# Per-token second-layer bias term reworked: four routing tiles packed into one strip transpose and multiplied by row-tiled bias matmuls, with more expert loads held back

A Trainium2 kernel in raw Bass, reviewed for correctness before it was run.

## The reference

~~~python
import numpy as np
import jax
import jax.numpy as jnp
def _softmax(x, axis=-1):
    return jax.nn.softmax(x, axis=axis)
def _gelu(x):
    return jax.nn.gelu(x, approximate=True)
def _silu(x):
    return jax.nn.silu(x)
def _sigmoid(x):
    return jax.nn.sigmoid(x)
def _layernorm(x, axis=-1, eps=1e-05):
    m = jnp.mean(x, axis=axis, keepdims=True)
    v = jnp.var(x, axis=axis, keepdims=True)
    return (x - m) / jnp.sqrt(v + eps)
def _scatter_add(tgt, idx, src, axis=0):
    return tgt.at[idx].add(src)
def _segment_sum(src, seg, n):
    return jax.ops.segment_sum(src, seg, n)
kernel_name = 'mk_audio_tower_d1_tok_audfeat768_r4_5dee88'
def setup_inputs(seed: int=0):
    np.random.seed(seed)
    _w = jnp.asarray
    def _rec_inputs():
        import jax
        import jax.numpy as jnp
        _rk = jax.random.key(seed)
        x = -0.000253961 + 1 * jax.random.normal(jax.random.fold_in(_rk, 1), (64, 90, 250), jnp.float32)
        return x
    x = _rec_inputs()
    def _L0_tok_setup():
        import jax, jax.numpy as jnp
        import numpy as np
        CHANNELS = 90
        PATCH = 16
        EMBED = 192
        key = jax.random.key(seed)
        k_x, k_w, k_b = jax.random.split(key, 3)
        in_feat = CHANNELS * PATCH
        x = jax.random.normal(k_x, (128, CHANNELS, 512), dtype=jnp.float32)
        bound = 1.0 / np.sqrt(in_feat)
        W = jax.random.uniform(k_w, (EMBED, in_feat), dtype=jnp.float32, minval=-bound, maxval=bound)
        b = jax.random.uniform(k_b, (EMBED,), dtype=jnp.float32, minval=-bound, maxval=bound)
        return {'x': x, 'W': W, 'b': b}
    _L0_tok_all = _L0_tok_setup()
    _L0_tok_in = {k: v for k, v in _L0_tok_all.items() if k in ('W', 'b')}
    del _L0_tok_all
    def _L0_attn_setup():
        import math
        import jax, jax.numpy as jnp
        import numpy as np
        B, N, D_IN, D_OUT = (8, 512, 192, 192)
        key = jax.random.key(seed)
        k1, k2, k3 = jax.random.split(key, 3)
        x = jax.random.normal(k1, (B, N, D_IN), dtype=jnp.float32)
        W_qkv = jax.random.normal(k2, (D_IN, 3 * D_OUT), dtype=jnp.float32) * (1.0 / math.sqrt(D_IN))
        b_qkv = jax.random.normal(k3, (3 * D_OUT,), dtype=jnp.float32) * 0.02
        return {'x': x, 'W_qkv': W_qkv, 'b_qkv': b_qkv}
    _L0_attn_all = _L0_attn_setup()
    _L0_attn_in = {k: v for k, v in _L0_attn_all.items() if k in ('W_qkv', 'b_qkv')}
    del _L0_attn_all
    def _L0_ffn_setup():
        import jax, jax.numpy as jnp
        import numpy as np
        E = 16
        K = 4
        H = 192
        I = 384
        LIMIT = 7.0
        ALPHA = 1.702
        EPS = 1e-05
        def rmsnorm(x, scale):
            xf = x.astype(jnp.float32)
            inv = jax.lax.rsqrt(jnp.mean(xf * xf, axis=-1, keepdims=True) + EPS)
            return (xf * inv).astype(x.dtype) * scale
        def swiglu(x, limit=LIMIT, alpha=ALPHA):
            x_glu = x[..., ::2]
            x_lin = x[..., 1::2]
            x_glu = jnp.minimum(x_glu, limit)
            x_lin = jnp.clip(x_lin, -limit, limit)
            return x_glu * jax.nn.sigmoid(alpha * x_glu) * (x_lin + 1.0)
        key = jax.random.key(seed)
        ks = jax.random.split(key, 7)
        s = 0.02
        return {'x': jax.random.normal(ks[0], (2, 256, H), dtype=jnp.float32), 'norm_scale': jnp.ones((H,), dtype=jnp.float32), 'gate_w': jax.random.normal(ks[1], (E, H), dtype=jnp.float32) * s, 'gate_b': jnp.zeros((E,), dtype=jnp.float32), 'mlp1_w': jax.random.normal(ks[2], (E, 2 * I, H), dtype=jnp.float32) * s, 'mlp1_b': jax.random.normal(ks[3], (E, 2 * I), dtype=jnp.float32) * s, 'mlp2_w': jax.random.normal(ks[4], (E, H, I), dtype=jnp.float32) * s, 'mlp2_b': jax.random.normal(ks[5], (E, H), dtype=jnp.float32) * s}
    _L0_ffn_all = _L0_ffn_setup()
    _L0_ffn_in = {k: v for k, v in _L0_ffn_all.items() if k in ('norm_scale', 'gate_w', 'gate_b', 'mlp1_w', 'mlp1_b', 'mlp2_w', 'mlp2_b')}
    del _L0_ffn_all
    return {'x': x, 'L0_tok_W': _L0_tok_in['W'], 'L0_tok_b': _L0_tok_in['b'], 'L0_attn_W_qkv': _L0_attn_in['W_qkv'], 'L0_attn_b_qkv': _L0_attn_in['b_qkv'], 'L0_ffn_norm_scale': _L0_ffn_in['norm_scale'], 'L0_ffn_gate_w': _L0_ffn_in['gate_w'], 'L0_ffn_gate_b': _L0_ffn_in['gate_b'], 'L0_ffn_mlp1_w': _L0_ffn_in['mlp1_w'], 'L0_ffn_mlp1_b': _L0_ffn_in['mlp1_b'], 'L0_ffn_mlp2_w': _L0_ffn_in['mlp2_w'], 'L0_ffn_mlp2_b': _L0_ffn_in['mlp2_b']}
def reference(x, L0_tok_W, L0_tok_b, L0_attn_W_qkv, L0_attn_b_qkv, L0_ffn_norm_scale, L0_ffn_gate_w, L0_ffn_gate_b, L0_ffn_mlp1_w, L0_ffn_mlp1_b, L0_ffn_mlp2_w, L0_ffn_mlp2_b):
    import jax
    import jax.numpy as jnp
    def _L0_tok_ref(x, W, b):
        import jax, jax.numpy as jnp
        import numpy as np
        CHANNELS = 90
        PATCH = 16
        EMBED = 192
        B, C, T = x.shape
        n = T // PATCH
        patches = x[:, :, :n * PATCH].reshape(B, C, n, PATCH)
        patches = patches.transpose(0, 2, 1, 3).reshape(B, n, C * PATCH)
        return jnp.einsum('bnf,ef->bne', patches, W) + b
    def _L0_attn_ref(x, W_qkv, b_qkv):
        import math
        import jax, jax.numpy as jnp
        import numpy as np
        B, N, D_IN, D_OUT = (8, 512, 192, 192)
        d_out = D_OUT
        qkv = jnp.einsum('bnd,de->bne', x, W_qkv) + b_qkv
        q = qkv[:, :, :d_out]
        k = qkv[:, :, d_out:2 * d_out]
        v = qkv[:, :, 2 * d_out:3 * d_out]
        scale = 1.0 / math.sqrt(d_out)
        scores = jnp.einsum('bqd,bkd->bqk', q, k) * scale
        attn = jax.nn.softmax(scores, axis=-1)
        context = jnp.einsum('bqk,bkd->bqd', attn, v)
        return context
    def _L0_ffn_ref(x, norm_scale, gate_w, gate_b, mlp1_w, mlp1_b, mlp2_w, mlp2_b):
        import jax, jax.numpy as jnp
        import numpy as np
        E = 16
        K = 4
        H = 192
        I = 384
        LIMIT = 7.0
        ALPHA = 1.702
        EPS = 1e-05
        def rmsnorm(x, scale):
            xf = x.astype(jnp.float32)
            inv = jax.lax.rsqrt(jnp.mean(xf * xf, axis=-1, keepdims=True) + EPS)
            return (xf * inv).astype(x.dtype) * scale
        def swiglu(x, limit=LIMIT, alpha=ALPHA):
            x_glu = x[..., ::2]
            x_lin = x[..., 1::2]
            x_glu = jnp.minimum(x_glu, limit)
            x_lin = jnp.clip(x_lin, -limit, limit)
            return x_glu * jax.nn.sigmoid(alpha * x_glu) * (x_lin + 1.0)
        B, T, _ = x.shape
        t = rmsnorm(x, norm_scale)
        g = jnp.einsum('bth,eh->bte', t, gate_w) + gate_b
        top_vals, top_idx = jax.lax.top_k(g, K)
        route_w = jax.nn.softmax(top_vals, axis=-1)
        t_flat = t.reshape(B * T, H)
        idx_flat = top_idx.reshape(B * T, K)
        w_flat = route_w.reshape(B * T, K)
        onehot = jax.nn.one_hot(idx_flat, E, dtype=t_flat.dtype)
        comb = jnp.einsum('nke,nk->ne', onehot, w_flat)
        h = jnp.einsum('nh,ech->nec', t_flat, mlp1_w) + mlp1_b
        a = swiglu(h)
        y = jnp.einsum('nec,ehc->neh', a, mlp2_w) + mlp2_b
        out_flat = jnp.einsum('neh,ne->nh', y, comb)
        return x + out_flat.reshape(B, T, H)
    h = _L0_tok_ref(x, L0_tok_W, L0_tok_b)
    h = h + _L0_attn_ref(_layernorm(h, axis=-1), L0_attn_W_qkv, L0_attn_b_qkv)
    h = h + _L0_ffn_ref(_layernorm(h, axis=-1), L0_ffn_norm_scale, L0_ffn_gate_w, L0_ffn_gate_b, L0_ffn_mlp1_w, L0_ffn_mlp1_b, L0_ffn_mlp2_w, L0_ffn_mlp2_b)
    return h
_drawn_inputs = setup_inputs
def setup_inputs(seed=0):
    import zlib
    import numpy as np
    out = dict(_drawn_inputs(seed))
    spreads = {'L0_ffn_norm_scale': (1.0, 0.6), 'L0_ffn_gate_b': (0.0, 0.71)}
    factors = {'L0_ffn_gate_w': 3.405,
     'L0_ffn_mlp1_w': 3.057,
     'L0_ffn_mlp1_b': 8.0,
     'L0_ffn_mlp2_w': 2.977,
     'L0_ffn_mlp2_b': 8.0}
    for name, (base, spread) in spreads.items():
        noise = np.random.default_rng([zlib.crc32(name.encode()), seed]).standard_normal(out[name].shape)
        drawn = base * np.exp(spread * noise) if base else spread * noise
        out[name] = jnp.asarray(drawn.astype(out[name].dtype))
    for name, factor in factors.items():
        out[name] = (out[name] * factor).astype(out[name].dtype)
    return out
~~~

## The kernel before

This version passed the check below.

Parts that the change does not touch are left out, as marked.

~~~python
from contextlib import ExitStack
import concourse.bass as bass
from concourse import mybir
F32 = mybir.dt.float32
F16 = mybir.dt.float16
I32 = mybir.dt.int32
U32 = mybir.dt.uint32
ALU = mybir.AluOpType
ACT = mybir.ActivationFunctionType
AX = mybir.AxisListType
CLIPS, CHANNELS, PATCH, SEQ = 64, 90, 16, 15
TOKENS = CLIPS * SEQ
TILES = 8
TT = TOKENS // TILES
FEAT = CHANNELS * PATCH
FC = 12
FK = FEAT // FC
H = 192
HC = 2
HK = H // HC
E, K, I = 16, 4, 384
IC = I // 128
SLOTS = 128
SLOT_BITS = 7
MT = TOKENS * K // SLOTS + E - 1
PAIRS = TILES * K
AHEAD = 2
EPS = 1e-5
LIMIT, ALPHA = 7.0, 1.702
SCALE = 1.0 / float(H) ** 0.5
OFF_CLIP = -1.0e30
ROW = 2 * H - 128 + E
W1E = HC * 2 * I
HF = 128
HR = H - HF
ROWE = 2 * I + I
BIASES = 2 * IC
W2E = IC * H
RING = 3
GATHERS = 6
PUTS = GATHERS
GROUP = 4
SETTLED = 12
HELD = 2
FIRST = (0, 2, 6, FC)
EARLY = TILES - 2
POOL_EVERY = 4
LANDED = 3
def audio_tower_kernel(nc, x, tok_w, tok_b, qkv_w, qk_b, v_b, norm_scale, gate_w, gate_b,
                       w1, b1, w2, b2, out):
    ctx = ExitStack()
    with ctx:
        def sb(name, shape, dt=F32):
            return ctx.enter_context(nc.sbuf_tensor(name, shape, dt))
        def sem(name):
            return ctx.enter_context(nc.semaphore(name))
        t_rows = nc.dram_tensor("t_rows", (TOKENS, ROW), F32).ap()
        w1_sb = sb("w1_sb", [128, E * ROWE])
        b1_rows = sb("b1_rows", [E * BIASES, 128])
        b1_sb = sb("b1_sb", [128, E * BIASES])
        bias_now = sb("bias_now", [128, 2, BIASES])
        w2_sb = sb("w2_sb", [128, E * W2E])
        tokw = sb("tokw", [128, FC * H])
        tokw_sb = tokw[0:FK, :].rearrange("p (c n) -> p c n", c=FC)
        qkvw = sb("qkvw", [128, HC * (3 * H + 2)])
        qkvw_sb = qkvw[0:HK, :].rearrange("p (c n) -> p c n", c=HC)
        gatew_sb = sb("gatew_sb", [HK, HC, E])
        b2_sb = sb("b2_sb", [E, H])
        tokb_sb = sb("tokb_sb", [TT, H])
        vb_sb = sb("vb_sb", [TT, H])
        qkb_sb = sb("qkb_sb", [HK, 4])
        nscale_sb = sb("nscale_sb", [TT, H])
        gateb_sb = sb("gateb_sb", [TT, E])
        ident = sb("ident", [128, 128])
        clip_mask = sb("clip_mask", [TT, TT])
        before = sb("before", [TT, SLOTS], F16)
        ones = sb("ones", [TT, SLOTS], F16)
        iota_e = sb("iota_e", [TT, E])
        iota_s = sb("iota_s", [TT, SLOTS], F16)
        token_id = sb("token_id", [TT, TILES])
# ... lines 81 to 117 left out
        topi = sb("topi", [TT, TILES, 8], U32)
        topif = sb("topif", [TT, TILES, K])
        nh = TILES * K * E
        hot = tokw[0:TT, 0:nh].rearrange("p (i k e) -> p i k e", i=TILES, k=K)
        prod = tokw[0:TT, nh:2 * nh].rearrange("p (i k e) -> p i k e", i=TILES, k=K)
        hot3 = tokw[0:TT, 0:nh].rearrange("p (c e) -> p c e", e=E)
        prod3 = tokw[0:TT, nh:2 * nh].rearrange("p (c e) -> p c e", e=E)
        mask = sb("mask", [TT, TILES, E], F16)
        dv = sb("dv", [TT, TILES, K])
        ev = sb("ev", [TT, TILES, K])
        es = sb("es", [TT, TILES])
        route = sb("route", [TT, TILES, K])
        comb = sb("comb", [TT, TILES, E])
        comb_prod = qkvw[0:TT, 0:K * TILES * E].rearrange("p (k i e) -> p k i e", k=K, i=TILES)
        combT = sb("combT", [E, TILES, TT])
        cnt_i = tokw[0:E, 2 * nh:2 * nh + 2 * TT].bitcast(I32).rearrange("p (a t) -> p a t", a=2)
        cnt_t = sb("cnt_t", [E, TT], F16)
        cnt_c = sb("cnt_c", [E, 1])
        upto = sb("upto", [E, E], F16)
        iota_c = sb("iota_c", [E, MT])
        ended = sb("ended", [E, MT], F16)
        o = K * TILES * E
        pos_i = qkvw[0:TT, o:o + 3 * PAIRS].bitcast(I32).rearrange("p (a c) -> p a c", a=3)
        pos_lo = qkvw[0:TT, o + 3 * PAIRS:o + 4 * PAIRS]
        pos_hi = qkvw[0:TT, o + 4 * PAIRS:o + 5 * PAIRS].bitcast(F16)[:, 0:PAIRS]
        owner = sb("owner", [1, -(-MT // GROUP) * GROUP], I32)
        pad_now = sb("pad_now", [SLOTS, MT])
        get_row = sb("get_row", [SLOTS, MT], U32)
        put_row = sb("put_row", [SLOTS, MT], U32)
        xg_all = sb("xg_all", [128, GATHERS * ROW])
        xg = [xg_all[:, c * ROW:(c + 1) * ROW] for c in range(GATHERS)]
        ysb_all = sb("ysb_all", [128, PUTS * H])
        ysb = [ysb_all[:, c * H:(c + 1) * H] for c in range(PUTS)]
# ... lines 151 to 166 left out
        bank = [ctx.enter_context(nc.psum_tensor(f"bank{n}", [128, 512], F32)) for n in range(8)]
        ps_emb = [bank[int(i == 1)][0:TT, 0:H] for i in range(TILES)]
        ps_hT = bank[2][0:HK, 0:HC * TT].rearrange("p (c t) -> p c t", c=HC)
        o = HC * (H + 1)
        ps_fold = bank[3][0:HK, 0:o].rearrange("p (c n) -> p c n", c=HC)
        ps_fold_k = bank[3][0:HK, o:o + HC]
        ps_fold_1 = bank[3][0:TT, o + HC:o + HC + 1]
        ps_key = bank[3][0:HK, 0:HC * TT].rearrange("p (c t) -> p c t", c=HC)
        ps_v = bank[4][0:TT, 0:H + 1]
        ps_s = bank[5][0:TT, 0:TT]
        ps_pT = bank[6][0:TT, 0:TT]
        ps_o = bank[7][0:TT, 0:H]
        late = [bank[int(i < TILES - 1)] for i in range(TILES)]
        ps_tT = [late[i][0:HK, 0:HC * TT].rearrange("p (c t) -> p c t", c=HC) for i in range(TILES)]
        ps_gate = [late[i][0:TT, HC * TT:HC * TT + E] for i in range(TILES)]
        ps_end = bank[7][0:E, 0:1]
        ps_owner = bank[7][0:1, 1:1 + MT]
        ps_rank = bank[4][0:TT, 0:TILES * E]
        ps_cnt = bank[5][0:E, 0:TT]
        ps_rows = bank[6][0:SLOTS, 0:2 * MT]
        ps_cT = [bank[n][0:E, 0:4 * TT].rearrange("p (c t) -> p c t", c=4) for n in (0, 1)]
        ps_b2 = [bank[n][0:TT, 0:2 * H].rearrange("p (c t) -> p c t", c=2) for n in (3, 2, 4, 5)]
        ps_up = [(bank[0][:, 0:I], bank[1][:, 0:I]), (bank[2][:, 0:I], bank[5][:, 0:I])]
        ps_xT = bank[3][:, 0:2 * SLOTS].rearrange("p (c t) -> p c t", c=2)
        ps_b1 = bank[7][:, 64:64 + E * BIASES]
        ps_y = bank[4][:, 0:H]
        s_x = [sem(f"s_x{c}") for c in range(RING)]
        s_first = [sem(f"s_first{n}") for n in range(len(FIRST) - 1)]
        s_small = sem("s_small")
        s_qkvw = sem("s_qkvw")
        s_b1 = sem("s_b1")
        s_b1T = sem("s_b1T")
        s_b1c = sem("s_b1c")
        s_w = [sem(f"s_w{e}") for e in range(E)]
        s_ready = sem("s_ready")
        N_SMALL = 5
        s_tokb = sem("s_tokb")
        s_pool = sem("s_pool")
        s_const = sem("s_const")
        s_iotas = sem("s_iotas")
        s_emb = sem("s_emb")
        s_h = sem("s_h")
        s_stat = sem("s_stat")
        s_rstd = sem("s_rstd")
        s_hn = sem("s_hn")
        s_hT = sem("s_hT")
        s_hTc = sem("s_hTc")
        s_fold = sem("s_fold")
# ... lines 215 to 233 left out
        s_t = sem("s_t")
        s_trow = sem("s_trow")
        s_tT = sem("s_tT")
        s_tTc = sem("s_tTc")
# ... lines 238 to 248 left out
        s_route = sem("s_route")
        s_comb = sem("s_comb")
        s_cT = sem("s_cT")
        s_cTc = sem("s_cTc")
        s_b2 = sem("s_b2")
        s_b2c = sem("s_b2c")
        s_cntc = sem("s_cntc")
# ... lines 256 to 299 left out
        def _(sp):
            for n in range(len(FIRST) - 1):
                c = slice(FIRST[n], FIRST[n + 1])
                sp.dma_start(tokw_sb[:, c, :], tok_w[:, c, :]).then_inc(s_first[n], 16)
                sp.dma_start(x_ring[:, 0, c], x[0][:, c, :]).then_inc(s_first[n], 16)
            def load_expert(e):
                o, q = e * ROWE, HF - HK
                sp.dma_start(w1_sb[0:HK, o:o + 2 * I], w1[e][:, 0:2 * I]).then_inc(s_w[e], 16)
                sp.dma_start(w1_sb[HK:HF, o:o + 2 * I], w1[e][0:q, 2 * I:4 * I]).then_inc(s_w[e], 16)
                for part in range(2):
                    sp.dma_start(w1_sb[HR * part:HR * part + HR, o + 2 * I:o + 3 * I],
                                 w1[e][q:HK, (2 + part) * I:(3 + part) * I]).then_inc(s_w[e], 16)
                sp.dma_start(w2_sb[:, e * W2E:(e + 1) * W2E], w2[e]).then_inc(s_w[e], 16)
            sp.dma_start(tokb_sb[:, :], tok_b.broadcast_to([TT, H])).then_inc(s_tokb, 16)
            sp.dma_start(qkvw_sb[:, :, 0:3 * H + 1], qkv_w).then_inc(s_qkvw, 16)
            sp.dma_start(qkb_sb[:, :], qk_b).then_inc(s_qkvw, 16)
            sp.dma_start(vb_sb[:, :], v_b.broadcast_to([TT, H])).then_inc(s_small, 16)
            for i in range(1, TILES):
                if i >= RING:
                    sp.wait_ge(s_emb, i - RING + 1)
                sp.dma_start(x_ring[:, i % RING], x[i]).then_inc(s_x[i % RING], 16)
                if i == 1:
                    sp.dma_start(nscale_sb[:, :], norm_scale.broadcast_to([TT, H])).then_inc(s_small, 16)
                    sp.dma_start(gateb_sb[:, :], gate_b.broadcast_to([TT, E])).then_inc(s_small, 16)
                    sp.dma_start(gatew_sb[:, :, :], gate_w).then_inc(s_small, 16)
                    sp.dma_start(b2_sb[:, :], b2).then_inc(s_small, 16)
                if i == RING:
                    sp.dma_start(b1_rows[:, :], b1.rearrange("o e (a n) -> (o e a) n", n=128)).then_inc(s_b1, 16)
                if i > RING:
                    load_expert(i - RING - 1)
            for e in range(TILES - RING - 1, E - HELD):
                load_expert(e)
            for e in range(E - HELD):
                sp.wait_ge(s_w[e], 16 * 5)
                sp.sem_inc(s_ready, 1)
            for m in range(LANDED):
                sp.wait_ge(*got(m))
            sp.wait_ge(s_b2c, 4)
            sp.dma_start(out[0:TOKENS, :].rearrange("(i p) n -> p i n", p=TT), h[:, :, :]).then_inc(s_base_out, 16)
            for e in range(E - HELD, E):
                load_expert(e)
            for e in range(E - HELD, E):
                sp.wait_ge(s_w[e], 16 * 5)
                sp.sem_inc(s_ready, 1)
            sp.wait_ge(s_base_out, 16)
            for m in range(MT - PUTS, MT):
                sp.wait_ge(s_put[m % PUTS], put(m))
        @block.gpsimd
        def _(pool):
# ... lines 349 to 355 left out
            link(g.memset(eps_sb[:, :], EPS))
            link(g.memset(minus_half[:, :], -0.5))
            link(g.memset(ident[:, :], 0.0))
            g.affine_select(out=ident[:, :], in_=ident[:, :], compare_op=ALU.not_equal, fill=1.0, base=0,
                            pattern=[[-1, 128]], channel_multiplier=1).then_inc(s_const, 1)
            link(g.memset(clip_mask[:, :], 0.0))
            cm = clip_mask[:, :].rearrange("p (b w) -> p b w", w=SEQ)
            link(g.affine_select(out=cm, in_=cm, compare_op=ALU.is_ge, fill=OFF_CLIP, base=0,
                                 pattern=[[-SEQ, TT // SEQ], [0, SEQ]], channel_multiplier=1))
            g.affine_select(out=cm, in_=cm, compare_op=ALU.is_ge, fill=OFF_CLIP, base=SEQ - 1,
                            pattern=[[SEQ, TT // SEQ], [0, SEQ]], channel_multiplier=-1).then_inc(s_const, 1)
            g.memset(ones[:, :], 1.0).then_inc(s_const, 1)
            link(g.memset(before[:, :], 1.0))
            g.affine_select(out=before[:, :], in_=before[:, :], compare_op=ALU.is_ge, fill=0.0, base=-1,
                            pattern=[[1, SLOTS]], channel_multiplier=-1).then_inc(s_const, 1)
            link(g.memset(lower[:, :, :], float(SLOTS)))
            g.affine_select(out=lower[:, :, :], in_=lower[:, :, :], compare_op=ALU.is_ge, fill=0.0, base=-1,
                            pattern=[[0, TILES], [1, E]], channel_multiplier=-1).then_inc(s_const, 1)
            link(g.memset(upto[:, :], 1.0))
            g.affine_select(out=upto[:, :], in_=upto[:, :], compare_op=ALU.is_ge, fill=0.0, base=0,
                            pattern=[[1, E]], channel_multiplier=-1).then_inc(s_const, 1)
            pool.wait_ge(s_const, 6)
            g.iota(int_sb[:, 0, :], pattern=[[1, 160]], base=0, channel_multiplier=0).then_inc(s_iotas, 1)
            g.iota(int_sb[:, 1, 0:TILES], pattern=[[TT, TILES]], base=0, channel_multiplier=1).then_inc(s_iotas, 1)
            g.iota(int_sb[:, 2, 0:1], pattern=[[1, 1]], base=TOKENS, channel_multiplier=1).then_inc(s_iotas, 1)
            def root(i):
                pool.wait_ge(s_stat, i + 1)
                link(g.tensor_tensor(var_eps[:, i:i + 1], mv[:, i, 1:2], eps_sb[:, :], ALU.add))
                g.tensor_tensor(rstd[:, i:i + 1], var_eps[:, i:i + 1], minus_half[:, 0:1], ALU.pow).then_inc(s_rstd, 1)
            def v_bias(i):
                pool.wait_ge(s_hn, i + 1)
                g.tensor_tensor(h[:, i, :], h[:, i, :], vb_sb[:, :], ALU.add).then_inc(s_vb, 1)
            def root2(i):
                pool.wait_ge(s_stat2, i + 1)
                link(g.tensor_scalar(var2[:, i, 1:2], mv2[:, i, 1:2], 1.0 + EPS, EPS * EPS, ALU.mult, ALU.add))
                g.tensor_tensor(rstd2[:, i, 1:2], var2[:, i, 1:2], minus_half[:, 0:1], ALU.pow).then_inc(s_rms, 1)
                link(g.tensor_tensor(var2[:, i, 0:1], mv2[:, i, 1:2], eps_sb[:, :], ALU.add))
                g.tensor_tensor(rstd2[:, i, 0:1], var2[:, i, 0:1], minus_half[:, 0:1], ALU.pow).then_inc(s_rstd2, 1)
            def add_norm2(i):
# ... lines 395 to 397 left out
                pool.wait_ge(s_u, i + 1)
                g.tensor_tensor(h[:, i, :], h[:, i, :], ln2[:, i, :], ALU.add).then_inc(s_base, 1)
            for i in range(AHEAD):
                root(i)
                if i == 0:
                    pool.wait_ge(s_small, 16 * N_SMALL)
                v_bias(i)
            for i in range(TILES + 2):
# ... lines 406 to 409 left out
                if 2 <= i < TILES:
                    add_norm2(i - 2)
                if i + AHEAD < TILES:
                    v_bias(i + AHEAD)
            for i in range(TILES - 2, TILES):
                add_norm2(i)
            pool.wait_ge(s_route, 1)
            for k in range(K):
                ins = g.tensor_tensor(comb_prod[:, k], hot[:, :, k, :],
                                      route[:, :, k].unsqueeze(2).to_broadcast([TT, TILES, E]), ALU.mult)
            link(ins)
            link(g.tensor_tensor(comb_prod[:, 0:2], comb_prod[:, 0:2], comb_prod[:, 2:4], ALU.add))
            g.tensor_tensor(comb[:, :, :], comb_prod[:, 0], comb_prod[:, 1], ALU.add).then_inc(s_comb, 1)
            pool.wait_ge(s_pos, 1)
            for c in range(POOL_EVERY - 1, PAIRS, POOL_EVERY):
                g.tensor_scalar(lo_hot[:, c, :], iota_s[:, :], pos_lo[:, c:c + 1], None,
                                ALU.is_equal).then_inc(s_hot_pool, 1)
            def gather(m, slot):
                g.indirect_dma_start(out=xg[slot], out_offset=None, in_=t_rows,
                                     in_offset=bass.IndirectOffsetOnAxis(ap=get_row[:, m:m + 1], axis=0),
                                     ).then_inc(got(m)[0], 16)
            def scatter(m):
                if m >= 1:
                    count = pool.value_load(landed[0:1, m:m + 1], min_val=16, max_val=16 * (MT // PUTS + 2))
                if m >= 2:
# ... lines 435 to 439 left out
                g.indirect_dma_start(out=out,
                                     out_offset=bass.IndirectOffsetOnAxis(ap=put_row[:, m:m + 1], axis=0),
                                     in_=ysb[m % PUTS], in_offset=None, compute_op=ALU.add,
                                     bounds_check=TOKENS - 1, oob_is_err=False,
                                     ).then_inc(s_put[m % PUTS], 16)
            g.iota(before_it[:, :], pattern=[[16, MT // PUTS + 1], [0, PUTS]],
                   base=16, channel_multiplier=0).then_inc(s_uses, 1)
            pool.wait_ge(s_table, 1)
            pool.wait_ge(s_trow, 16 * (2 * TILES + 1))
            for m in range(GATHERS - 1):
                gather(m, m)
# ... lines 451 to 464 left out
        def _(act):
            a = nc.scalar
            def copy_hT(i):
                act.wait_ge(s_hT, i + 1)
                if i >= 2:
                    act.wait_ge(s_v, i - 1)
                    act.wait_ge(s_s, i - 1)
                a.copy(hT[:, i % 2], ps_hT).then_inc(s_hTc, 1)
            def softmax(i):
                act.wait_ge(s_nmax, i + 1)
# ... lines 475 to 478 left out
            def copy_pT(i):
                act.wait_ge(s_pT, i + 1)
                if i >= 1:
                    act.wait_ge(s_o, i)
                a.copy(probT[:, :], ps_pT).then_inc(s_pTc, 1)
            def copy_v(i):
                act.wait_ge(s_v, i + 1)
                if i >= 2:
                    act.wait_ge(s_o, i - 1)
                a.copy(v[:, i % 2, :], ps_v).then_inc(s_vc, 1)
            def copy_tT(i):
                act.wait_ge(s_tT, i + 1)
                if i >= 2:
                    act.wait_ge(s_gate, i - 1)
                a.copy(tT[:, i % 2], ps_tT[i]).then_inc(s_tTc, 1)
            def store_t(i):
                act.wait_ge(s_t, i + 1)
                act.dma_start(t_rows[i * TT:(i + 1) * TT, 0:H], hn[:, i, :]).then_inc(s_trow, 16)
                act.dma_start(t_rows[i * TT:(i + 1) * TT, H:H + HR], hn[:, i, HF:H]).then_inc(s_trow, 16)
            act.wait_ge(s_fold, 1)
            a.copy(fold[:, :, :], ps_fold[:, :, 0:H]).then_inc(s_foldc, 1)
            a.activation(fold_k[:, :], ps_fold_k, ACT.Copy, scale=SCALE).then_inc(s_foldc, 1)
            a.activation(fold_q, ps_fold[:, :, H], ACT.Copy, scale=SCALE).then_inc(s_foldc, 1)
# ... lines 502 to 506 left out
                    copy_pT(i - 1)
                if i >= 3:
                    copy_tT(i - 3)
                if i < TILES:
                    copy_v(i)
                if i + 1 < TILES:
                    copy_hT(i + 1)
                if i >= 3:
                    store_t(i - 3)
            act.wait_ge(s_dv, 1)
            a.activation(ev[:, :, :], dv[:, :, :], ACT.Exp).then_inc(s_ev, 1)
            act.wait_ge(s_comb, 1)
            act.dma_start(t_rows.rearrange("(i p) n -> p i n", p=TT)[:, :, H + HR:ROW], comb[:, :, :]).then_inc(s_trow, 16)
            for n in range(2):
                act.wait_ge(s_cT, n + 1)
                a.copy(combT[:, 4 * n:4 * n + 4, :], ps_cT[n]).then_inc(s_cTc, 1)
            act.wait_ge(s_hi, 1)
            for i in range(TILES):
                c = slice(K * i, K * i + K)
                a.activation(hi_val[:, c, 0, :], hi_val[:, c, 1, :], ACT.Copy,
                             scale=token_id[:, i:i + 1]).then_inc(s_hi_val, 1)
            a.activation(gs[:, 0:1], pad_row[:, 0:1], ACT.Silu)
            act.wait_ge(s_owner, 1)
            experts = []
            def copy_xT(j):
                act.wait_ge(s_xT, j + 1)
                if j >= 2:
                    act.wait_ge(s_up, j - 1)
                a.copy(xT[:, j % 2], ps_xT).then_inc(s_xTc, 1)
            def copy_weight(j):
                if j >= GATHERS:
                    act.wait_ge(s_yc, j + 1 - GATHERS)
                slot = j % GATHERS
                a.activation(weight[:, slot:slot + 1], xg[slot][:, bass.ds(experts[j] + H + HR, 1)], ACT.Copy,
                             scale=1.0 / ALPHA).then_inc(s_weight, 1)
            def stage_half(j):
# ... lines 543 to 547 left out
                if j % GROUP == 0:
                    experts.extend(owners(mybir.EngineType.Activation, j // GROUP))
                a.copy(stage[:, j % 2, 0:2 * I], w1_sb[:, bass.ds(experts[j] * ROWE, 2 * I)]).then_inc(s_stage_0, 1)
            def copy_y(j):
                act.wait_ge(s_y, j + 1)
# ... lines 553 to 575 left out
        def _(dve):
# ... lines 577 to 591 left out
            def embed(i):
                dve.wait_ge(s_emb, i + 1)
                d.tensor_tensor(h[:, i, :], ps_emb[i], tokb_sb[:, :], ALU.add).then_inc(s_h, 1)
                dve.wait_ge(s_h, i + 1)
                link(d.bn_stats(bn[:, i, :], h[:, i, :]))
# ... lines 597 to 601 left out
            def scores(i):
# ... lines 603 to 606 left out
                d.scalar_tensor_tensor(out=sm[:, :], in0=ps_s, scalar=v[:, i % 2, H:H + 1], in1=clip_mask[:, :],
                                       op0=ALU.add, op1=ALU.add).then_inc(s_sm, 1)
                if i >= 1:
                    d.reciprocal(rsum[:, i - 1:i], psums[:, i - 1:i]).then_inc(s_rsum, 1)
                dve.wait_ge(s_sm, i + 1)
                d.tensor_reduce(nmax[:, i:i + 1], sm[:, :], AX.X, ALU.max, negate=True).then_inc(s_nmax, 1)
            def copy_key(i):
                dve.wait_ge(s_key, i + 1)
                if i >= 2:
                    dve.wait_ge(s_s, i - 1)
                d.scalar_tensor_tensor(out=key[:, i % 2], in0=ps_key, scalar=SCALE,
                                       in1=fold_k[:, :].unsqueeze(2).to_broadcast([HK, HC, TT]),
                                       op0=ALU.mult, op1=ALU.add).then_inc(s_keyc, 1)
            def add_gate_bias(j):
                dve.wait_ge(s_gate, j + 1)
                dve.wait_ge(s_rms, j + 1)
                d.scalar_tensor_tensor(out=logits[:, j, :], in0=ps_gate[j], scalar=rstd2[:, j, 1:2],
                                       in1=gateb_sb[:, :], op0=ALU.mult, op1=ALU.add).then_inc(s_logit, 1)
            def largest(j):
                dve.wait_ge(s_logit, j + 1)
# ... lines 627 to 630 left out
            def residual_and_pick(i, j):
# ... lines 632 to 634 left out
                d.scalar_tensor_tensor(out=h[:, i, :], in0=ps_o, scalar=rsum[:, i:i + 1], in1=h[:, i, :],
                                       op0=ALU.mult, op1=ALU.add).then_inc(s_h2, 1)
                if j >= 0:
                    add_gate_bias(j)
# ... lines 639 to 659 left out
            def biases():
# ... lines 661 to 663 left out
                d.tensor_copy(c[:, :, 0, :], p[:, :, 0, :])
                d.tensor_scalar(c[:, :, 1, :], p[:, :, 1, :], 1.0, None, ALU.add).then_inc(s_b1c, 1)
            def hots(lo, hi):
                c = slice(K * lo, K * hi)
# ... lines 668 to 671 left out
                with nc.allow_low_precision("counts of 0 and 1 are exact"):
                    d.tensor_reduce(mask[:, lo:hi, :], hot[:, lo:hi, :, :].rearrange("p i k e -> p i e k"), AX.X,
                                    ALU.add).then_inc(s_mask, 1)
            dve.wait_ge(s_const, 2)
            dve.wait_ge(s_small, 16 * N_SMALL)
            dve.wait_ge(s_foldc, 4)
            d.tensor_scalar(clip_mask[:, :], clip_mask[:, :], fold_1[:, :], None, ALU.add).then_inc(s_mask_c, 1)
            dve.wait_ge(s_mask_c, 1)
            for i in range(TILES + 2):
# ... lines 681 to 714 left out
            dve.wait_ge(s_cnt, 1)
            link(d.tensor_scalar(cnt_i[:, 0, :], ps_cnt, float(SLOTS - 1), None, ALU.add))
            link(d.tensor_scalar(cnt_i[:, 1, :], cnt_i[:, 0, :], SLOT_BITS, None, ALU.arith_shift_right))
            d.tensor_copy(cnt_t[:, :], cnt_i[:, 1, :]).then_inc(s_cntc, 1)
# ... lines 719 to 721 left out
            with nc.allow_low_precision("whole numbers"):
                link(d.tensor_reduce(pos_i[:, 0, :], prod3, AX.X, ALU.add))
            d.tensor_scalar(pos_i[:, 1, :], pos_i[:, 0, :], SLOTS - 1, None, ALU.bitwise_and)
            link(d.tensor_scalar(pos_i[:, 2, :], pos_i[:, 0, :], SLOT_BITS, None, ALU.arith_shift_right))
# ... lines 726 to 741 left out
            link(d.tensor_scalar(pad_now[:, :], ps_rows[:, MT:2 * MT], pad_row[:, 1:2], pad_row[:, 0:1],
                                 ALU.mult, ALU.add))
            d.tensor_tensor(put_row[:, :], pad_now[:, :], ps_rows[:, 0:MT], ALU.add).then_inc(s_table, 1)
            experts = []
            def stage_rest(j):
# ... lines 747 to 754 left out
                    dve.wait_ge(s_linc, j - 1)
                d.tensor_copy(bias_now[:, j % 2, :],
                              b1_sb[:, bass.ds(experts[j] * BIASES, BIASES)]).then_inc(s_bias, 1)
            biases()
            dve.wait_ge(s_b1c, 1)
            stage_rest(0)
            dve.wait_ge(s_owner, 2)
            dve.wait_ge(s_uses, 1)
            link(d.tensor_tensor(landed[:, 1:MT], owned[:, 1:MT], owned[:, 0:MT - 1], ALU.not_equal))
            d.scalar_tensor_tensor(out=landed[:, 1:MT], in0=landed[:, 1:MT], scalar=16.0, in1=before_it[:, 0:MT - 1],
                                   op0=ALU.mult, op1=ALU.add).then_inc(s_table, 1)
            dve.wait_ge(s_base, TILES)
            for q in range(4):
                dve.wait_ge(s_b2, q + 1)
                d.tensor_tensor(h[:, 2 * q:2 * q + 2, :], h[:, 2 * q:2 * q + 2, :], ps_b2[q],
                                ALU.add).then_inc(s_b2c, 1)
            for j in range(MT):
                if j + 1 < MT:
                    stage_rest(j + 1)
                ps_glu, ps_lin = ps_up[j % 2]
                dve.wait_ge(s_up, j + 1)
                dve.wait_ge(s_bias, j + 1)
                if j >= 1:
                    dve.wait_ge(s_gs, j)
                for m in range(IC):
                    c = slice(m * SLOTS, (m + 1) * SLOTS)
                    ins = d.tensor_scalar(glu[:, c], ps_glu[:, c], bias_now[:, j % 2, m:m + 1], LIMIT, ALU.add, ALU.min)
                ins.then_inc(s_gluc, 1)
                if j >= 1:
                    dve.wait_ge(s_a, j)
                for m in range(IC):
                    c = slice(m * SLOTS, (m + 1) * SLOTS)
                    ins = d.tensor_scalar(lin[:, c], ps_lin[:, c], bias_now[:, j % 2, IC + m:IC + m + 1], LIMIT + 1.0,
                                          ALU.add, ALU.min)
                ins.then_inc(s_linc, 1)
                dve.wait_ge(s_linc, j + 1)
# ... lines 791 to 796 left out
        def _(pe):
            t = nc.tensor
            def turn_h(i):
# ... lines 800 to 802 left out
                for c in range(HC):
                    ins = t.transpose(ps_hT[:, c, :], hn[:, i, c * HK:(c + 1) * HK], ident[0:TT, 0:TT])
                ins.then_inc(s_hT, 1)
            def embed(i):
# ... lines 807 to 854 left out
            def turn_p(i):
                pe.wait_ge(s_prob, i + 1)
                if i >= 1:
                    pe.wait_ge(s_pTc, i)
                t.transpose(ps_pT, prob[:, :], ident[0:TT, 0:TT]).then_inc(s_pT, 1)
            def context(i):
                pe.wait_ge(s_pTc, i + 1)
                pe.wait_ge(s_vc, i + 1)
                if i >= 1:
                    pe.wait_ge(s_h2, i)
                t.matmul(ps_o, probT[:, :], v[:, i % 2, 0:H], start=True, stop=True).then_inc(s_o, 1)
            def turn_t(i):
                pe.wait_ge(s_u, i + 1)
# ... lines 868 to 889 left out
            embed(1)
            pe.wait_ge(s_small, 16 * N_SMALL)
            for i in range(TILES + 2):
                if 1 <= i <= TILES:
# ... lines 894 to 917 left out
            m2 = mask[:, :, :].rearrange("p i e -> p (i e)")
            t.matmul(ps_rank, before[:, 0:TT], m2, start=True, stop=False)
            for s in range(1, TILES):
                t.matmul(ps_rank[:, s * E:TILES * E], ones[:, 0:TT], m2[:, 0:(TILES - s) * E],
                         start=False, stop=False)
            pe.wait_ge(s_cntc, 1)
            t.matmul(ps_rank, cnt_t[:, :], lower[:, :, :].rearrange("p i e -> p (i e)"),
                     start=False, stop=True).then_inc(s_rank, 1)
            t.matmul(ps_end, upto[:, :], cnt_t[:, 0:1], start=True, stop=True).then_inc(s_end, 1)
            pe.wait_ge(s_comb, 1)
            pe.wait_ge(s_logit, TILES)
            for n in range(2):
                for i in range(4):
                    ins = t.transpose(ps_cT[n][:, i, :], comb[:, 4 * n + i, :], ident[0:TT, 0:TT])
                ins.then_inc(s_cT, 1)
            def bias2(q):
                pe.wait_ge(s_cTc, q // 2 + 1)
                for i in range(2):
                    ins = t.matmul(ps_b2[q][:, i, :], combT[:, 2 * q + i, :], b2_sb[:, :],
                                   start=True, stop=True)
                ins.then_inc(s_b2, 1)
            bias2(0)
            bias2(1)
            for c in range(PAIRS):
                if c % K == 0:
                    by_pool = (c + K) // POOL_EVERY
                    pe.wait_ge(s_hot, c + K - by_pool)
                    pe.wait_ge(s_hot_pool, by_pool)
                    pe.wait_ge(s_hi_val, c // K + 1)
                ins = t.matmul(ps_rows, lo_hot[:, c, :], hi_val[:, c, :, :],
                               start=(c == 0), stop=(c == PAIRS - 1))
            ins.then_inc(s_rows, 1)
            pe.wait_ge(s_ended, 1)
            t.matmul(ps_owner, ones[0:E, 0:1], ended[:, :], start=True, stop=True).then_inc(s_own, 1)
            bias2(2)
            pe.wait_ge(s_owner, 2)
            pe.wait_ge(s_b1, 16)
            t.transpose(ps_b1, b1_rows[:, :], ident[0:E * BIASES, 0:E * BIASES]).then_inc(s_b1T, 1)
            experts = []
            def turn_x(j):
                pe.wait_ge(*got(j))
                t.transpose(ps_xT[:, 0, :], xg[j % GATHERS][:, 0:HF], ident[:, :])
                t.transpose(ps_xT[:, 1, :], xg[j % GATHERS][:, HF:HF + 2 * HR],
                            ident[:, :]).then_inc(s_xT, 1)
            def here(j):
                if j < SETTLED:
                    pe.wait_ge(s_ready, pe.value_load(owner[0:1, j:j + 1], min_val=0, max_val=E - 1) + 1)
# ... lines 965 to 968 left out
            def up(j):
                b = j % 2
                for part in range(2):
                    for m in range(IC):
                        o = part * I + m * 128
                        t.matmul(ps_up[b][part][:, m * SLOTS:(m + 1) * SLOTS], stage[:, b, o:o + 128], xT[:, b, 0, :],
                                 start=(m == 0), stop=False, skip_group_check=True)
                for m in range(IC):
                    for part in range(2):
                        rows = slice(HR * part, HR * part + HR)
                        o = 2 * I + m * 128
                        ins = t.matmul(ps_up[b][part][:, m * SLOTS:(m + 1) * SLOTS], stage[rows, b, o:o + 128],
                                       xT[rows, b, 1, :], start=False, stop=True, skip_group_check=True)
                return ins
            def down(j):
                pe.wait_ge(s_a, j + 1)
                if j >= 1:
                    pe.wait_ge(s_yc, j)
                for c in range(IC):
                    ins = t.matmul(ps_y, aT[:, j % 2, c * SLOTS:(c + 1) * SLOTS], w2_sb[:, bass.ds(experts[j] * W2E + c * H, H)],
                                   start=(c == 0), stop=(c == IC - 1))
                ins.then_inc(s_y, 1)
            here(0)
            here(1)
            bias2(3)
            pe.wait_ge(s_b2c, 1)
            turn_x(0)
            experts.extend(owners(mybir.EngineType.PE, 0))
            for j in range(MT):
                if j + 2 < MT:
                    here(j + 2)
                pe.wait_ge(s_stage_0, j + 1)
                pe.wait_ge(s_stage_1, j + 1)
                pe.wait_ge(s_xTc, j + 1)
                if j >= 2:
                    pe.wait_ge(s_gluc, j - 1)
                    pe.wait_ge(s_linc, j - 1)
                up(j).then_inc(s_up, 1)
                if j + 1 < MT:
                    if (j + 1) % GROUP == 0:
                        experts.extend(owners(mybir.EngineType.PE, (j + 1) // GROUP))
                    if j == 0:
                        pe.wait_ge(s_b2c, 4)
                    turn_x(j + 1)
                if j >= 1:
                    down(j - 1)
            down(MT - 1)
def kernel(**inputs):
# ... lines 1017 to 1026 left out
    arrays = {
# ... lines 1028 to 1040 left out
        "w2": w2,
        "b2": a["L0_ffn_mlp2_b"],
    }
    arrays = {f"in_{k}": np.ascontiguousarray(v) for k, v in arrays.items()}
    nc = bacc.Bacc("TRN2", target_bir_lowering=False, num_devices=1)
    args = [nc.dram_tensor(k, v.shape, mybir.dt.from_np(v.dtype), kind="ExternalInput").ap()
            for k, v in arrays.items()]
    out = nc.dram_tensor("out", (TOKENS + SLOTS, H), F32, kind="ExternalOutput").ap()
# ... lines 1049 to 1052 left out
~~~

## The change

The routing weights of four token tiles are laid in 32-column strips of one zero-padded buffer, so two full transposes replace eight small ones. Each transposed tile then sits on its own 32-partition strip. The bias matrix is loaded four times at matching partitions, so four small-K matmuls can run on different row groups of the PE array into four different banks. All eight bias products are issued together before the slot-table matmuls. Four experts instead of two are loaded after the base output is stored, which shortens the early DMA queue.

~~~diff
--- before.py
+++ after.py
@@ -40,9 +40,11 @@
 GATHERS = 6
 PUTS = GATHERS
 GROUP = 4
 SETTLED = 12
-HELD = 2
+HELD = 4
+ROWS = 4
+STRIP = 128 // ROWS
 FIRST = (0, 2, 6, FC)
 EARLY = TILES - 2
 POOL_EVERY = 4
 LANDED = 3
@@ -64,9 +66,9 @@
         tokw_sb = tokw[0:FK, :].rearrange("p (c n) -> p c n", c=FC)
         qkvw = sb("qkvw", [128, HC * (3 * H + 2)])
         qkvw_sb = qkvw[0:HK, :].rearrange("p (c n) -> p c n", c=HC)
         gatew_sb = sb("gatew_sb", [HK, HC, E])
-        b2_sb = sb("b2_sb", [E, H])
+        b2_sb = sb("b2_sb", [128, H])
         tokb_sb = sb("tokb_sb", [TT, H])
         vb_sb = sb("vb_sb", [TT, H])
         qkb_sb = sb("qkb_sb", [HK, 4])
         nscale_sb = sb("nscale_sb", [TT, H])
@@ -126,11 +128,12 @@
         dv = sb("dv", [TT, TILES, K])
         ev = sb("ev", [TT, TILES, K])
         es = sb("es", [TT, TILES])
         route = sb("route", [TT, TILES, K])
-        comb = sb("comb", [TT, TILES, E])
+        comb_all = sb("comb_all", [TT, TILES, STRIP])
+        comb = comb_all[:, :, 0:E]
         comb_prod = qkvw[0:TT, 0:K * TILES * E].rearrange("p (k i e) -> p k i e", k=K, i=TILES)
-        combT = sb("combT", [E, TILES, TT])
+        combT = sb("combT", [128, TILES // ROWS, TT])
         cnt_i = tokw[0:E, 2 * nh:2 * nh + 2 * TT].bitcast(I32).rearrange("p (a t) -> p a t", a=2)
         cnt_t = sb("cnt_t", [E, TT], F16)
         cnt_c = sb("cnt_c", [E, 1])
         upto = sb("upto", [E, E], F16)
@@ -183,9 +186,9 @@
         ps_owner = bank[7][0:1, 1:1 + MT]
         ps_rank = bank[4][0:TT, 0:TILES * E]
         ps_cnt = bank[5][0:E, 0:TT]
         ps_rows = bank[6][0:SLOTS, 0:2 * MT]
-        ps_cT = [bank[n][0:E, 0:4 * TT].rearrange("p (c t) -> p c t", c=4) for n in (0, 1)]
+        ps_cT = [bank[n][:, 0:TT] for n in (0, 1)]
         ps_b2 = [bank[n][0:TT, 0:2 * H].rearrange("p (c t) -> p c t", c=2) for n in (3, 2, 4, 5)]
         ps_up = [(bank[0][:, 0:I], bank[1][:, 0:I]), (bank[2][:, 0:I], bank[5][:, 0:I])]
         ps_xT = bank[3][:, 0:2 * SLOTS].rearrange("p (c t) -> p c t", c=2)
         ps_b1 = bank[7][:, 64:64 + E * BIASES]
@@ -198,9 +201,9 @@
         s_b1T = sem("s_b1T")
         s_b1c = sem("s_b1c")
         s_w = [sem(f"s_w{e}") for e in range(E)]
         s_ready = sem("s_ready")
-        N_SMALL = 5
+        N_SMALL = 4 + ROWS
         s_tokb = sem("s_tokb")
         s_pool = sem("s_pool")
         s_const = sem("s_const")
         s_iotas = sem("s_iotas")
@@ -321,9 +324,10 @@
                 if i == 1:
                     sp.dma_start(nscale_sb[:, :], norm_scale.broadcast_to([TT, H])).then_inc(s_small, 16)
                     sp.dma_start(gateb_sb[:, :], gate_b.broadcast_to([TT, E])).then_inc(s_small, 16)
                     sp.dma_start(gatew_sb[:, :, :], gate_w).then_inc(s_small, 16)
-                    sp.dma_start(b2_sb[:, :], b2).then_inc(s_small, 16)
+                    for r in range(ROWS):
+                        sp.dma_start(b2_sb[r * STRIP:r * STRIP + E, :], b2).then_inc(s_small, 16)
                 if i == RING:
                     sp.dma_start(b1_rows[:, :], b1.rearrange("o e (a n) -> (o e a) n", n=128)).then_inc(s_b1, 16)
                 if i > RING:
                     load_expert(i - RING - 1)
@@ -364,8 +368,9 @@
                                  pattern=[[-SEQ, TT // SEQ], [0, SEQ]], channel_multiplier=1))
             g.affine_select(out=cm, in_=cm, compare_op=ALU.is_ge, fill=OFF_CLIP, base=SEQ - 1,
                             pattern=[[SEQ, TT // SEQ], [0, SEQ]], channel_multiplier=-1).then_inc(s_const, 1)
             g.memset(ones[:, :], 1.0).then_inc(s_const, 1)
+            link(g.memset(comb_all[:, :, :], 0.0))
             link(g.memset(before[:, :], 1.0))
             g.affine_select(out=before[:, :], in_=before[:, :], compare_op=ALU.is_ge, fill=0.0, base=-1,
                             pattern=[[1, SLOTS]], channel_multiplier=-1).then_inc(s_const, 1)
             link(g.memset(lower[:, :, :], float(SLOTS)))
@@ -418,9 +423,9 @@
                 ins = g.tensor_tensor(comb_prod[:, k], hot[:, :, k, :],
                                       route[:, :, k].unsqueeze(2).to_broadcast([TT, TILES, E]), ALU.mult)
             link(ins)
             link(g.tensor_tensor(comb_prod[:, 0:2], comb_prod[:, 0:2], comb_prod[:, 2:4], ALU.add))
-            g.tensor_tensor(comb[:, :, :], comb_prod[:, 0], comb_prod[:, 1], ALU.add).then_inc(s_comb, 1)
+            g.tensor_tensor(comb, comb_prod[:, 0], comb_prod[:, 1], ALU.add).then_inc(s_comb, 1)
             pool.wait_ge(s_pos, 1)
             for c in range(POOL_EVERY - 1, PAIRS, POOL_EVERY):
                 g.tensor_scalar(lo_hot[:, c, :], iota_s[:, :], pos_lo[:, c:c + 1], None,
                                 ALU.is_equal).then_inc(s_hot_pool, 1)
@@ -515,12 +520,12 @@
                     store_t(i - 3)
             act.wait_ge(s_dv, 1)
             a.activation(ev[:, :, :], dv[:, :, :], ACT.Exp).then_inc(s_ev, 1)
             act.wait_ge(s_comb, 1)
-            act.dma_start(t_rows.rearrange("(i p) n -> p i n", p=TT)[:, :, H + HR:ROW], comb[:, :, :]).then_inc(s_trow, 16)
+            act.dma_start(t_rows.rearrange("(i p) n -> p i n", p=TT)[:, :, H + HR:ROW], comb).then_inc(s_trow, 16)
             for n in range(2):
                 act.wait_ge(s_cT, n + 1)
-                a.copy(combT[:, 4 * n:4 * n + 4, :], ps_cT[n]).then_inc(s_cTc, 1)
+                a.copy(combT[:, n, :], ps_cT[n]).then_inc(s_cTc, 1)
             act.wait_ge(s_hi, 1)
             for i in range(TILES):
                 c = slice(K * i, K * i + K)
                 a.activation(hi_val[:, c, 0, :], hi_val[:, c, 1, :], ACT.Copy,
@@ -763,12 +768,11 @@
             link(d.tensor_tensor(landed[:, 1:MT], owned[:, 1:MT], owned[:, 0:MT - 1], ALU.not_equal))
             d.scalar_tensor_tensor(out=landed[:, 1:MT], in0=landed[:, 1:MT], scalar=16.0, in1=before_it[:, 0:MT - 1],
                                    op0=ALU.mult, op1=ALU.add).then_inc(s_table, 1)
             dve.wait_ge(s_base, TILES)
-            for q in range(4):
-                dve.wait_ge(s_b2, q + 1)
-                d.tensor_tensor(h[:, 2 * q:2 * q + 2, :], h[:, 2 * q:2 * q + 2, :], ps_b2[q],
-                                ALU.add).then_inc(s_b2c, 1)
+            dve.wait_ge(s_b2, 2)
+            for r in range(ROWS):
+                d.tensor_tensor(h[:, r::ROWS, :], h[:, r::ROWS, :], ps_b2[r], ALU.add).then_inc(s_b2c, 1)
             for j in range(MT):
                 if j + 1 < MT:
                     stage_rest(j + 1)
                 ps_glu, ps_lin = ps_up[j % 2]
@@ -926,19 +930,16 @@
             t.matmul(ps_end, upto[:, :], cnt_t[:, 0:1], start=True, stop=True).then_inc(s_end, 1)
             pe.wait_ge(s_comb, 1)
             pe.wait_ge(s_logit, TILES)
             for n in range(2):
-                for i in range(4):
-                    ins = t.transpose(ps_cT[n][:, i, :], comb[:, 4 * n + i, :], ident[0:TT, 0:TT])
-                ins.then_inc(s_cT, 1)
-            def bias2(q):
-                pe.wait_ge(s_cTc, q // 2 + 1)
-                for i in range(2):
-                    ins = t.matmul(ps_b2[q][:, i, :], combT[:, 2 * q + i, :], b2_sb[:, :],
-                                   start=True, stop=True)
+                t.transpose(ps_cT[n], comb_all[:, ROWS * n:ROWS * n + ROWS, :].rearrange("p i e -> p (i e)"),
+                            ident[0:TT, 0:TT]).then_inc(s_cT, 1)
+            for n in range(2):
+                pe.wait_ge(s_cTc, n + 1)
+                for r in range(ROWS):
+                    rows = slice(r * STRIP, r * STRIP + E)
+                    ins = t.matmul(ps_b2[r][:, n, :], combT[rows, n, :], b2_sb[rows, :], start=True, stop=True)
                 ins.then_inc(s_b2, 1)
-            bias2(0)
-            bias2(1)
             for c in range(PAIRS):
                 if c % K == 0:
                     by_pool = (c + K) // POOL_EVERY
                     pe.wait_ge(s_hot, c + K - by_pool)
@@ -948,9 +949,8 @@
                                start=(c == 0), stop=(c == PAIRS - 1))
             ins.then_inc(s_rows, 1)
             pe.wait_ge(s_ended, 1)
             t.matmul(ps_owner, ones[0:E, 0:1], ended[:, :], start=True, stop=True).then_inc(s_own, 1)
-            bias2(2)
             pe.wait_ge(s_owner, 2)
             pe.wait_ge(s_b1, 16)
             t.transpose(ps_b1, b1_rows[:, :], ident[0:E * BIASES, 0:E * BIASES]).then_inc(s_b1T, 1)
             experts = []
@@ -989,9 +989,8 @@
                                    start=(c == 0), stop=(c == IC - 1))
                 ins.then_inc(s_y, 1)
             here(0)
             here(1)
-            bias2(3)
             pe.wait_ge(s_b2c, 1)
             turn_x(0)
             experts.extend(owners(mybir.EngineType.PE, 0))
             for j in range(MT):
~~~

## The check

The check is the build for the chip, then a run in the instruction-level simulator with its race detector on. The run must end, and the outputs must be finite and agree with the reference within bounds. The ways it can end:

A. it passes
B. a data race: two accesses to the same memory (SBUF, PSUM or DRAM) that nothing orders, a PSUM bank conflict among them
C. a semaphore race: a wait that different increments can meet, or an increment or clear that is not ordered with a wait and can change what the wait sees
D. deadlock or hang: instructions wait on each other for ever, whether the build finds the cycle, the simulator stops, or the run times out
E. NaN or inf turns up in an output or on the way
F. wrong values: finite, but they differ from the reference by more than the check allows
G. a read of memory that was never written or still holds another tile's data, or an access out of bounds
H. the build refuses the kernel: no space, an operand or instruction that the hardware rules do not allow, or a check of the builder such as low-precision accumulation
I. the chip stops the program with an error

## The review, before the run

**Layout.** `comb_all[:, 4n:4n+4, :]` flattens to [120, 128], so its transpose puts tile 4n+r, expert e on partition 32r+e. `combT[rows, n, :]` against `b2_sb[rows, :]` therefore gives tile 4n+r in `ps_b2[r][:, n, :]`. DVE adds it to `h[:, r::ROWS, :]`, which is tiles r and r+4. The indices agree.

**Uninitialised reads.** The transpose reads the padding columns. `link(g.memset(comb_all[:, :, :], 0.0))` runs on Pool long before `s_comb`, and PE waits on `s_comb`. The matmuls read only 16 rows of each strip, all loaded. Safe.

**Counts.**
- `s_small` receives vb, nscale, gateb, gatew and four b2 loads: 8 = `4 + ROWS`.
- `s_b2` gets one increment per n, and DVE waits for 2.
- `s_b2c` still reaches 4, and its first increment frees bank 3 for `turn_x(0)`.
- `s_cT` and `s_cTc` each reach 2. ACT makes both copies before it waits on `s_hi`, so there is no cycle with the PAIRS loop.

**HELD = 4.** Experts 12 to 15 wait for `s_b2c` 4 and three gathers. `here(0)` to `here(2)`, which precede PE's `s_b2c` 4 wait, concern low-numbered experts, so no cycle appears. `s_ready` still reaches 16.

**Space.** `combT` shrinks from 3840 to 960 bytes per partition and `comb` grows by 512. It fits.

**Row tiles.** Of the bias products, each bank is written by one row strip only, so two of their strips never meet in a bank. Both `start=True` groups in a bank are single matmuls on disjoint columns, so clearing written-bits loses nothing. A K=16 operand starting at partition 96 is new here; the Trainium skill's TensorE page lists 96 as a legal row position. A small build risk remains.

**PSUM banks, one by one.**
- Banks 0 and 1 (`ps_cT`): earlier readers are closed by `pe.wait_ge(s_logit, TILES)` and the gate's own waits. `up(0)` follows the `s_cTc` waits.
- Banks 3 and 2: already written at this point in the old program.
- Bank 5 held `ps_cnt`. DVE reads it before incrementing `s_cntc`, and PE waits on `s_cntc` before the last rank matmul. Safe.
- Bank 4 held `ps_rank = bank[4][0:TT, 0:TILES * E]`. This is the doubtful one.

**Bank 4.** PE finishes `ps_rank` with `.then_inc(s_rank, 1)`. DVE then reads it to form `prod`, in the hidden lines just before `d.tensor_reduce(pos_i[:, 0, :], prod3, ...)`. The old code wrote bank 4 with `bias2(2)`, after the PAIRS loop. That loop waits on `s_hot`, which DVE increments only after the positions came out of `ps_rank`, so the placement was the ordering.

Now r=2 of n=0 writes `bank[4][0:TT, 0:192]` before the PAIRS loop. That covers all 128 rank columns with `start=True`.

The waits between `s_rank` and this write are `s_comb`, `s_logit` and `s_cTc`:
- `s_comb` comes from Pool after `s_route`.
- `s_logit` dates from the gate.
- `s_cTc` comes from ACT after `s_comb` and `s_cT`.

None descends from DVE's rank read unless `s_route` is incremented after it. The visible order makes that unlikely. The exponentials are ready right after `s_dv`, and DVE has idle time before `dve.wait_ge(s_cnt, 1)`. The three hidden lines after `s_cntc` are just enough for the `s_rank` wait and the product. Pool also consumes `s_route` before `s_pos`.

So a PE write and a DVE read of the same bytes, bank and quadrants have no ordering edge. Even if Pool's comb arithmetic usually lets DVE finish first, that is timing and not order. The skill's PSUM page treats this pair as a collision hazard. The repair is a PE wait on a DVE increment after the rank read (`s_pos` would serve) before the r=2 matmul.

Least trust: the bank-4 entry of `ps_b2`, now written before the PAIRS loop.

A 0.15, B 0.68, C 0.02, D 0.02, E 0.01, F 0.02, G 0.02, H 0.07, I 0.01

Forecast: B

## The result

The version failed with a data race.

~~~text
PsumBankConflict: PSUM bank conflict (core 0): PE WRITE(bank4) and the earlier DVE READ(bank4) both use PSUM bank 4, partitions 0-31, and nothing orders them: the earlier instruction is DVE instruction #149 and engine PE is only synchronized with DVE instructions through #148. Two engines may not access one 2048-byte PSUM bank within the same 32-partition quadrant at the same time, reads included and whether or not their bytes overlap (here partitions 0-119 on DVE and 0-119 on PE): the bank is one single-ported RAM per partition and the hardware does not arbitrate. On trn2 the NEFF runs to completion and NRT reports TRAINIUM_NC_ERROR_TYPE_PSUM_COLLISION (NRT_EXEC_COMPLETED_WITH_ERR, code 1004), a colliding read can return corrupted data and a colliding Activation or DVE write is mostly dropped; measured for every pairing of a PE write, an Activation read or write and a DVE read or write in one block, clean across quadrants and across banks. Order the two with a semaphore wait, or put them on different banks. (neuron-cc's scheduler fences such pairs, in a pass concourse does not run; Tile serializes the accesses to each PSUM bank.)
Prior Instruction I-3156 : DVE TensorTensor wait:S[s_rank]>=1 out=[dt.float32@tokw_set+512:[[2304, 120], [1, 512]]] in=[dt.float32@tokw_set:[[2304, 120], [1, 512]], dt.float32@bank4_set:[[512, 120], [16, 8], [0, 4], [1, 16]]] op=AluOpType.mult  update:S[s_dve]++1
Current Instruction I-5194 :  PE Matmult out=[dt.float32@bank4_set:[[512, 120], [1, 192]]] in=[dt.float32@b2_sb_set+12288:[[192, 16], [1, 192]], dt.float32@combT_set+15360:[[240, 16], [1, 120]]] start_tensor_calc=True stop_tensor_calc=True tile_size=(32, 128) tile_position=(64, 0) 
~~~

## The repair

A later version passed the same check. Against the failing version:

~~~diff
--- before.py
+++ after.py
@@ -927,18 +927,19 @@
             pe.wait_ge(s_cntc, 1)
             t.matmul(ps_rank, cnt_t[:, :], lower[:, :, :].rearrange("p i e -> p (i e)"),
                      start=False, stop=True).then_inc(s_rank, 1)
             t.matmul(ps_end, upto[:, :], cnt_t[:, 0:1], start=True, stop=True).then_inc(s_end, 1)
             pe.wait_ge(s_comb, 1)
             pe.wait_ge(s_logit, TILES)
             for n in range(2):
                 t.transpose(ps_cT[n], comb_all[:, ROWS * n:ROWS * n + ROWS, :].rearrange("p i e -> p (i e)"),
                             ident[0:TT, 0:TT]).then_inc(s_cT, 1)
+            pe.wait_ge(s_pos, 1)
             for n in range(2):
                 pe.wait_ge(s_cTc, n + 1)
                 for r in range(ROWS):
                     rows = slice(r * STRIP, r * STRIP + E)
                     ins = t.matmul(ps_b2[r][:, n, :], combT[rows, n, :], b2_sb[rows, :], start=True, stop=True)
                 ins.then_inc(s_b2, 1)
             for c in range(PAIRS):
                 if c % K == 0:
                     by_pool = (c + K) // POOL_EVERY
~~~

## Why

**The fault.** Two of the views on PSUM bank 4 meet here: `ps_rank = bank[4][0:TT, 0:TILES * E]` and, through the list `for n in (3, 2, 4, 5)`, `ps_b2[2]`. PE fills `ps_rank` and signals `.then_inc(s_rank, 1)`. DVE then reads it. The changed PE code writes the bank again without waiting for that read.

**Matching the message.** The earlier instruction is a DVE multiply with `wait:S[s_rank]>=1`, reading `bank4_set` and writing `tokw_set+512`. Since `nh` is 8·4·16 = 512, the output is `prod`. The read broadcasts 8 × 16 rank columns over K = 4.

The current instruction is a matmul into 192 columns of bank 4 at offset 0, so n = 0. Its operands start at `b2_sb_set+12288` = 64·192 and `combT_set+15360` = 64·240, and its `tile_position` is (64, 0). Partition 64 is r·STRIP with r = 2. It is therefore the third matmul of the first trip of `for n in range(2):`.

**Why nothing orders them.** After the rank matmul, PE waits on `s_comb`, `s_logit` and `s_cTc` only. The tool says PE is synchronized with DVE through #148 and the read is #149. So the Pool and ACT chain behind `s_comb` and `s_cTc` carries no edge from the rank read. That #148 is the `cnt_t` copy that increments `s_cntc` fits the code order but is an inference.

**What had ordered them.** In the old program bank 4 was written by `bias2(2)`, placed after the PAIRS loop and after `pe.wait_ge(s_ended, 1)`. The loop waits on `s_hot` and `s_hot_pool`, and Pool's share starts only after `pool.wait_ge(s_pos, 1)`. Of the bias products, only `bias2(0)` and `bias2(1)` came before that loop in the old code, and they write banks 3 and 2. The change merged all eight products into one loop before PAIRS, and bank 4 lost an ordering that had come from the waits before its old place in the program.

**The repair.** It is one line, `pe.wait_ge(s_pos, 1)`, before the bias loop. `prod3` is reduced into `pos_i`, and the positions signalled by `s_pos` come from there, so the wait follows the rank read. The line that increments `s_pos` is in a part left out; the passing run shows the edge is enough. This is a true dependency from reader to next writer, so it cures the race and does not merely silence the check.

It adds no cycle. PE increments `s_rank` before the new wait, DVE reaches the positions after `s_rank`, and DVE's wait for `s_b2` stands later in its program.

The wait also delays the products into banks 3, 2 and 5, which were not reported. Placing it only before r = 2 of the first trip should be enough; not run.

The strips, the zeroed padding, the fourfold `b2_sb` load, `N_SMALL` and `HELD = 4` are unchanged in the version that passed, so none of them had to change for the check to pass.

**Not settled.** The tool reports missing order, with the DVE read earlier. It does not show the write landing before or during the read, nor a wrong value.

## On a chip

It could do harm on a chip: the Trainium skill's PSUM page states that a TensorE write and a VectorE access to one bank and quadrant at the same time raise `PSUM_COLLISION`, end the run with status 1004 and mostly give the reader wrong data. By the code, a write that came first would also replace the rank columns, because the matmul has `start=True` over columns 0 to 191. Whether the two meet depends on how long DVE takes against the Pool and ACT steps before the matmul, which no run shows.

## The review in hindsight

The review forecast B and named the right pair: the r = 2, n = 0 matmul into bank 4 against DVE's read of `ps_rank`. The deciding step was to ask what the old position of `bias2(2)` had supplied, and then to trace each remaining wait (`s_comb`, `s_logit`, `s_cTc`) back to its DVE origin. The open condition on `s_route` was stated openly, and the tool's "through #148" settles it. The proposed fix, a PE wait on `s_pos`, is the repair that passed, there placed before the whole bias loop.

One real flaw lies elsewhere. For `HELD = 4` it says `here(0)` to `here(2)` "concern low-numbered experts". That depends on the routing data and was not shown by any line; a heavily skewed routing is not ruled out there. It did no harm in the run that passed. The build risk it kept for partition 96 did not come about, since the program was built and reached the simulator.

## What to carry to other kernels

When a matmul is moved earlier in the PE program, list every PSUM bank it writes and find the last earlier access to each bank by each other engine, the readers of its previous contents above all. Then name the wait that carries each such access's completion to PE in the new position. A wait that stood between the old position and the producer may have been the only ordering, even if it was written for other data. When several groups are merged into one loop over banks, do this for each bank separately, since one bank can be unsafe while the others are free.
